# A change to a kernel

A Trainium2 kernel in raw Bass. Each change is traced through the code before it is run; then its result is given, and at the end why.

## The inputs

From the reference program:

~~~python
kernel_name = 'mk_seq_postln_d1_jaxref_r8_fe4c9a'
~~~

The reference program's inputs, by name, type and shape:

~~~text
L0_attn_X: float32 [32, 256, 128]
L0_attn_Wq: float32 [2, 8, 128, 16]
L0_attn_Wk: float32 [2, 8, 128, 16]
L0_attn_Wv: float32 [2, 8, 128, 16]
L0_attn_W_G: float32 [2, 128, 128]
L0_attn_W_O: float32 [2, 128, 128]
L0_attn_gn_w: float32 [2, 128]
L0_attn_gn_b: float32 [2, 128]
L0_attn_ln1_w: float32 [2, 128]
L0_attn_ln1_b: float32 [2, 128]
L0_attn_ln2_w: float32 [2, 128]
L0_attn_ln2_b: float32 [2, 128]
L0_attn_ffn_w1: float32 [2, 128, 512]
L0_attn_ffn_b1: float32 [2, 512]
L0_attn_ffn_w2: float32 [2, 512, 128]
L0_attn_ffn_b2: float32 [2, 128]
L0_ffn_ln_g: float32 [128]
L0_ffn_ln_b: float32 [128]
L0_ffn_wq: float32 [128, 128]
L0_ffn_wk: float32 [128, 128]
L0_ffn_wv: float32 [128, 128]
L0_ffn_wo: float32 [128, 128]
L0_ffn_gate_w: float32 [8, 128]
L0_ffn_w1: float32 [8, 128, 512]
L0_ffn_b1: float32 [8, 512]
L0_ffn_w2: float32 [8, 512, 128]
L0_ffn_b2: float32 [8, 128]
~~~

## The kernel

This version passes the check below. Parts that the changes do not touch are left out, as marked.

~~~python
from contextlib import ExitStack
import concourse.bass as bass
from concourse import mybir
F32 = mybir.dt.float32
BF16 = mybir.dt.bfloat16
ALU = mybir.AluOpType
ACT = mybir.ActivationFunctionType
AX = mybir.AxisListType
P = 128
D = 128
FFN = 512
NF = FFN // P
LAYERS = 2
SEQS, L = 32, 256
UNIT = 512
NC = UNIT // P
SPU = UNIT // L
UNITS = SEQS // SPU
# ... lines 19 to 26 stand in the diff
HEADS = SPU * RH
STACK_DMAS = 2 * TERMS
AH, AE = 32, 4
QUADS = 4
TILES = AH // QUADS
SLOT = 8
EXPERTS = 8
VW = 2 * AE
def flat(t):
    return t.rearrange("p a b -> p (a b)")
def layer_norm_stats(nc, dve, src, bn, mv, halves_done, halves_seen, done, count):
    for c in range(NC):
        last = nc.vector.bn_stats(bn[:, c], src[:, c])
    last.then_inc(halves_done, 1)
    dve.wait_ge(halves_done, count)
    dve.sem_inc(halves_seen, 1)
    for c in range(NC):
        last = nc.vector.bn_aggr(mv[:, c], bn[:, c])
    last.then_inc(done, 1)
# ... lines 46 to 50 left out
def normalise(nc, dve, src, dst, mv, rstd, rstd_done, count, done):
    dve.wait_ge(rstd_done, count)
    for c in range(NC):
        last = nc.vector.tensor_scalar(dst[:, c], src[:, c], mv[:, c, 0:1], rstd[:, c:c + 1],
                                       ALU.subtract, ALU.mult)
    last.then_inc(done, 1)
def retention_block(nc, bank, x1_all, X, Wq, Wk, Wv, W_G, W_O, gn_w, gn_b, ln1_w, ln1_b, ln2_w, ln2_b,
                    ffn_w1, ffn_b1, ffn_w2, ffn_b2, c_xpos, c_mask, c_ident):
    x_units = X.rearrange("(n s) (h p) d -> p n (s h) d", s=SPU, p=P)
    with ExitStack() as ctx:
        def sb(name, shape, dt=F32):
            return ctx.enter_context(nc.sbuf_tensor(name, shape, dt))
        def two(name, shape, dt=F32):
            return [sb(f"{name}{u}", shape, dt) for u in range(2)]
        used = []
        def sem(name):
            used.append(nc.alloc_semaphore(name))
            return used[-1]
        def sems(names):
            return [[sem(f"{n}_{u}") for u in range(2)] for n in names.split()]
# ... lines 71 to 99 left out
        part = two("part", [P, 2, PARTS, UNIT], BF16)
# ... lines 101 to 107 left out
        PB = 4
        prob = [[sb(f"prob{u}{i}", [P, 3, P]) for i in range(PB)] for u in range(2)]
# ... lines 110 to 115 left out
        stacks_free = sem("stacks_free")
        loaded, turned_w, padded = sem("weights_loaded"), sem("weights_turned"), sem("v_pad_zeroed")
# ... lines 118 to 124 left out
        part_done = [sems(f"{q}_part0 {q}_part1 {q}_part2") for q in "qk"]
        part_left = sems("q_left k_left")
        stacked, = sems("stacked")
        v_ready, tanh_done, gate_done, gates_done = sems("v_ready tanh_done gate_done gates_done")
# ... lines 129 to 138 left out
        def norm_count(it, l, second=0):
# ... lines 140 to 160 left out
        def _(sp):
            for dst, src in loads:
                with nc.allow_non_contiguous_dma("weights, once"):
                    sp.dma_start(dst, src).then_inc(loaded, 16)
            with sp.Fori(0, TURNS) as it:
# ... lines 166 to 171 left out
                for l in range(LAYERS):
                    n = sp.snap(it * LAYERS + (l + 1))
                    for u in range(2):
                        sp.wait_ge(pv_mm[u], (n - 1) * HEADS)
                        sp.sem_inc(stacks_free, 1)
                        for i, (stack, parts) in enumerate(((q_stack, Q_PART), (k_stack, K_PART))):
                            for p in range(PARTS):
                                sp.wait_ge(part_done[i][p][u], n)
                                for t in range(TERMS):
                                    if parts[t] == p:
                                        sp.dma_start(stack[u][t * RE:(t + 1) * RE], part[u][:, i, p]
                                                     ).then_inc(stacked[u], 16)
# ... lines 184 to 190 left out
        def _(pe):
# ... lines 192 to 215 left out
            with pe.Fori(0, TURNS) as it:
                for l in range(LAYERS):
# ... lines 218 to 238 left out
                    for u in range(2):
                        pe.wait_ge(stacked[u], n * (16 * STACK_DMAS))
                        pe.wait_ge(rotated[1][u], n)
                        pe.wait_ge(v_ready[u], n)
# ... lines 243 to 283 left out
        def _(act):
            act.wait_ge(loaded, all_loaded)
            act.wait_ge(padded, 1)
            with act.Fori(0, TURNS) as it:
                for l in range(LAYERS):
# ... lines 289 to 293 left out
                    for u in range(2):
                        act.wait_ge(stacked[u], (n - 1) * (16 * STACK_DMAS))
                        for i in range(2):
                            act.wait_ge(full[i][u], n)
                            nc.scalar.activation(part[u][:, i, 0], qk[u][:, i], ACT.Copy
                                                 ).then_inc(part_done[i][0][u], 1)
                    for u in range(2):
# ... lines 301 to 305 left out
                        a.then_inc(v_ready[u], 1)
# ... lines 307 to 314 left out
                    for u in range(2):
                        act.wait_ge(pv_mm[u], n * HEADS)
                        nc.scalar.activation(y[u][:], B(u, 1)[:], ACT.Copy).then_inc(y_done[u], 1)
# ... lines 318 to 322 left out
                    for u in range(2):
                        act.wait_ge(z_turn[u], n)
                        nc.scalar.activation(zT[u][:], B(u, 3)[:], ACT.Copy).then_inc(zT_done[u], 1)
# ... lines 326 to 363 left out
        def _(dve):
            dve.wait_ge(loaded, all_loaded)
            for l in range(LAYERS):
                for i in range(2):
                    src = wqk_raw[:, l, i].rearrange("p h e -> p e h")
# ... lines 369 to 378 left out
            with dve.Fori(0, TURNS) as it:
                for l in range(LAYERS):
                    n = it * LAYERS + (l + 1)
                    src = xin if l == 0 else res
# ... lines 383 to 391 left out
                    for u in range(2):
# ... lines 393 to 405 left out
                        for i in range(2):
                            dve.wait_ge(part_done[i][0][u], n)
                            nc.vector.tensor_tensor(qk[u][:, i], qk[u][:, i], part[u][:, i, 0], ALU.subtract
                                                    ).then_inc(part_left[i][u], 1)
                            dve.wait_ge(part_left[i][u], n)
                            nc.vector.tensor_copy(part[u][:, i, 1], qk[u][:, i]).then_inc(part_done[i][1][u], 1)
                            dve.wait_ge(part_done[i][1][u], n)
                            nc.vector.tensor_tensor(part[u][:, i, 2], qk[u][:, i], part[u][:, i, 1], ALU.subtract
                                                    ).then_inc(part_done[i][2][u], 1)
# ... lines 415 to 442 left out
                    for u in range(2):
                        dve.wait_ge(g_sd[u], n)
                        nc.vector.reciprocal(g_stat[u][:], g_sum[u][:]).then_inc(g_root[u], 1)
# ... lines 446 to 453 left out
                        nc.vector.scalar_tensor_tensor(flat(dev[u]), flat(gate_b[u]), 0.5, y[u][:], ALU.mult, ALU.add
                                                       ).then_inc(z_done[u], 1)
                    for u in range(2):
                        dve.wait_ge(o_mm[u], n)
                        nc.vector.tensor_tensor(flat(res[u]), B(u, 0)[:], flat(src[u]), ALU.add
# ... lines 459 to 461 left out
                    for u in range(2):
                        normalise(nc, dve, res[u], xh[u], mv[u], rstd[u], n_root[u], norm_count(it, l, 1), n2_done[u])
# ... lines 464 to 471 left out
                    dve.wait_ge(x_summed[u], it + 1)
                    layer_norm_stats(nc, dve, resb[u], bn[u], mv[u], n_half[u], n_seen[u], n_stat[u], norm_count(it, LAYERS))
# ... lines 474 to 490 stand in the diff
        def two(name, shape, dt=F32):
            return [sb(f"{name}{u}", shape, dt) for u in range(2)]
        sem = nc.alloc_semaphore
# ... lines 494 to 496 left out
        minus_one, zero = sb("minus_one", [P, 2, QUADS, TILES]), sb("zero", [P, 2, QUADS, TILES])
        g_s = sb("g_s", [P, 2])
        wqk_raw = sb("a_wqk_raw", [P, 2, D])
        wqk_p = sb("wqk_p", [P, 2, QUADS, AE, TILES])
        wv_s = sb("a_wv", [P, D])
        wo_p = sb("wo_p", [P, D])
        w1_s, w2_s = two("a_w1", [P, FFN]), two("a_w2", [P, NF, D])
        b1_s, b2_s = two("a_b1", [P, NF]), two("a_b2", [P, D])
        x_ln = sb("x_ln", [P, NC, D])
        bn, mv, var, rstd = sb("a_bn", [P, NC, 6]), sb("a_mv", [P, NC, 2]), sb("a_var", [P, NC]), sb("a_rstd", [P, NC])
        xh = sb("a_xh", [P, NC, D])
# ... lines 508 to 514 stand in the diff
        m_neg, m_left = sb("m_neg", [P, 2, QUADS, TILES]), sb("m_left", [P, 2, QUADS, TILES])
# ... lines 516 to 522 stand in the diff
        o_s, oT = sb("o_s", [P, NC, D]), sb("oT", [P, UNIT])
        hidden = sb("a_hidden", [P, NF, UNIT])
        y_s, y_out = sb("y_s", [P, NC, D]), sb("y_out", [P, NC, D])
        bn2, mv2, var2, rstd2 = (sb("a_bn2", [P, NC, 6]), sb("a_mv2", [P, NC, 2]), sb("a_var2", [P, NC]),
                                 sb("a_rstd2", [P, NC]))
        loaded, ready_dve, ready_pool = sem("a_loaded"), sem("a_ready_dve"), sem("a_ready_pool")
        x_ln_in, n_half, n_seen, n_stat, n_var, n_root, xh_done = map(sem, (
            "x_ln_in", "an_half", "an_seen", "an_stat", "an_var", "an_root", "xh_done"))
        x_turn, hT_done = sem("x_turn"), sem("hT_done")
# ... lines 532 to 538 stand in the diff
        m_neg_done, m_part0, m_left_done, m_part1, m_part2, m_turn, mT_done, m_in = map(sem, (
            "m_neg_done", "m_part0", "m_left_done", "m_part1", "m_part2", "m_turn", "mT_done", "m_in"))
        sums_inv, att_done, o_mm, x_res_in, o_done, o_turn, oT_done = map(sem, (
            "sums_inv", "att_done", "ao_mm", "x_res_in", "o_done", "o_turn", "oT_done"))
        w_in, f1_mm, gelu, f2_mm, x_b2_done, y_sum = map(sem, (
            "w_in", "af1_mm", "a_gelu", "af2_mm", "x_b2_done", "y_sum"))
        n2_half, n2_seen, n2_stat, n2_var, n2_root, y_ready, stored, sp_seen = map(sem, (
            "n2_half", "n2_seen", "n2_stat", "n2_var", "n2_root", "y_ready", "stored", "sp_seen"))
        W_DMAS = 4
        def wait(eng, s, n):
            if not isinstance(n, int) or n > 0:
                eng.wait_ge(s, n)
        def chunk(t, c):
# ... lines 552 to 557 stand in the diff
        loads = [(ident[:], c_ident), (wqk_raw[:, 0], wq), (wqk_raw[:, 1], wk), (wv_s[:], wv),
                 (g_s[:, 0:1], ln_g.rearrange("(p a) -> p a", a=1)), (g_s[:, 1:2], ln_b.rearrange("(p a) -> p a", a=1))]
        wo_rows = wo.rearrange("(t j d) n -> j d t n", j=QUADS, d=AE)
        for j in range(QUADS):
            for d in range(AE):
                r = (j * AE + d) * TILES
                loads.append((wo_p[r:r + TILES], wo_rows[j, d]))
# ... lines 565 to 567 left out
        def _(sp):
            for dst, src in loads:
                with nc.allow_non_contiguous_dma("weights, once"):
                    sp.dma_start(dst, src).then_inc(loaded, 16)
            def load_x_ln(p):
                p, n = sp.snap(p), sp.snap(p * 1)
                wait(sp, xh_done, n)
                sp.dma_start(x_ln[:].unsqueeze(1), x1_all[:, bass.ds(p, 1)]).then_inc(x_ln_in, 16)
            def load_x_res(p):
                p, n = sp.snap(p), sp.snap(p * 1)
                wait(sp, o_done, n)
                sp.sem_inc(sp_seen, 1)
                wait(sp, x_b2_done, n)
                sp.dma_start(x_res[:].unsqueeze(1), x1_all[:, bass.ds(p, 1)]).then_inc(x_res_in, 16)
            def load_expert(p, e, u):
                e = sp.snap(e)
                if u == 1 or not isinstance(p, int):
                    wait(sp, f2_mm, p - 1)
                    sp.sem_inc(sp_seen, 1)
                    wait(sp, x_b2_done, p - 1)
                    sp.sem_inc(sp_seen, 1)
                with nc.allow_non_contiguous_dma("bias by feature"):
                    sp.dma_start(w1_s[u][:].unsqueeze(1), w1.rearrange("e p n -> p e n")[:, bass.ds(e, 1)]
                                 ).then_inc(w_in, 16)
                    sp.dma_start(w2_s[u][:].unsqueeze(1), w2.rearrange("e (f p) n -> p e f n", p=P)[:, bass.ds(e, 1)]
                                 ).then_inc(w_in, 16)
                    sp.dma_start(b1_s[u][:].unsqueeze(1), b1.rearrange("e (f p) -> p e f", p=P)[:, bass.ds(e, 1)]
# ... lines 595 to 618 stand in the diff
                sp.sem_inc(sp_seen, 1)
                wait(sp, pv_out, (h + 1) * (TILES // 2))
# ... lines 621 to 627 stand in the diff
                sp.dma_start(out_units[:, bass.ds(p, 1)], y_out[:].unsqueeze(1)).then_inc(stored, 16)
            def slots(it, last):
                for k in range(SLOTS):
                    if k in MAX_AT and not (last and MAX_AT[k] > 3):
                        g = MAX_AT[k]
# ... lines 633 to 649 stand in the diff
                            spread_parts(it * 2 + 2 + u, u)
                    if k == F2_AT[0] + 3:
# ... lines 652 to 654 left out
            load_x_ln(0)
            load_expert(0, 0, 0)
# ... lines 657 to 663 stand in the diff
            sp.wait_ge(stored, 16 * UNITS)
        @block.tensor
        def _(pe):
            pe.wait_ge(loaded, all_loaded)
            pe.wait_ge(ready_dve, 1)
            pe.wait_ge(ready_pool, 1)
# ... lines 670 to 676 stand in the diff
            def prep_qk(p, i):
                wait(pe, hT_done, p + 1)
                if i == 1:
                    wait(pe, part_left[0], p + 1)
                nc.tensor.matmul(PREP[:], wqk_p[:, i].rearrange("p j d t -> p (j d t)"), hT[:], start=True, stop=True
                                 ).then_inc(qk_mm[i], 1)
            def prep_v(p):
                wait(pe, part_left[1], p + 1)
                for c in range(NC):
                    t = nc.tensor.matmul(chunk(PREP, c), chunk(hT, c), wv_s[:], start=True, stop=True)
# ... lines 687 to 692 stand in the diff
            def a_fill(it, a, f):
# ... lines 694 to 705 stand in the diff
                u, s, t = where(T)
# ... lines 707 to 719 stand in the diff
                wait(pe, b_exp, (n + 1) * FILLS)
                if T % 2 == 0:
                    wait(pe, pv_out, it * (SLOTS // 2) + T // 2)
                if t == 0 and s == 0:
                    wait(pe, v_ready, it * 2 + (T // PAIR_TILES + 1))
                for k in range(2):
                    for j in range(QUADS):
                        m = nc.tensor.matmul(PV_BANK[32 * j:32 * j + VW, (T % 2) * L:(T % 2 + 1) * L],
                                             v_ones[u][:, 2 * s + k, QUADS * t + j], prob[T % 2][:, k, j],
                                             start=(k == 0), stop=(k == 1), skip_group_check=True)
                m.then_inc(pv_mm, 1)
            def project(p):
                wait(pe, att_done, p * 2 + 2)
                wait(pe, y_sum, p)
                for c in range(NC):
                    t = nc.tensor.matmul(chunk(TAIL, c), chunk(att, c), wo_p[:], start=True, stop=True)
                t.then_inc(o_mm, 1)
            def turn_o(p):
                wait(pe, o_done, p + 1)
# ... lines 739 to 748 stand in the diff
                nc.tensor.matmul((PREP, TAIL)[f % 2][:], w1_s[u][:, f * P:(f + 1) * P], oT[:], start=True, stop=True
                                 ).then_inc(f1_mm, 1)
            def expert_out(p, u):
                wait(pe, gelu, (p + 1) * NF)
                for c in range(NC):
                    for f in range(NF):
                        t = nc.tensor.matmul(chunk(TAIL, c), chunk(hidden[:, f], c), w2_s[u][:, f],
                                             start=(f == 0), stop=(f == NF - 1))
                t.then_inc(f2_mm, 1)
            def slots(it, last):
                for k in range(SLOTS):
                    T, a = FIRST + k, FIRST + LEAD + k
                    for f in range(FILLS):
                        for u in range(2):
                            p = it * 2 + 2 + u
# ... lines 764 to 778 stand in the diff
                                project(p)
# ... lines 780 to 799 stand in the diff
                        if not (last and a >= SLOTS):
                            a_fill(it, a, f)
                        if f == 1 and not (last and T > SLOTS):
                            times_v(it, T - 1)
                    for u in range(2):
                        if k == F2_AT[u]:
                            expert_out(it * 2 + u, u)
            for p in range(2):
                prep_turn(p)
                prep_qk(p, 0)
# ... lines 810 to 818 stand in the diff
                    a_fill(0, T + LEAD, f)
                    if f == 1 and T >= 1:
# ... lines 821 to 825 left out
        def _(act):
# ... lines 827 to 829 left out
            def scale_hT(p):
                wait(act, x_turn, p + 1)
                nc.scalar.activation(hT[:], PREP[:], ACT.Identity, scale=g_s[:, 0:1], bias=g_s[:, 1:2]
# ... lines 833 to 839 stand in the diff
                wait(act, part_left[i], p + 1)
                nc.scalar.activation(part[:, i, 1], left[:], ACT.Copy).then_inc(part_done[i][1], 1)
            def keep_v(p, u):
                wait(act, v_mm, p + 1)
                wait(act, pv_mm, (p - 1) * PAIR_TILES)
                nc.scalar.activation(v_ones[u][:, :, :, 0:AE], PREP[:].rearrange("p (c h d) -> p c h d", c=NC, d=AE),
                                     ACT.Copy).then_inc(v_ready, 1)
            def keep_max(h):
                wait(act, m_in, h * (16 * QUADS))
                wait(act, m_turn, h + 1)
                nc.scalar.activation(mT[:], PREP[:, 0:L], ACT.Copy).then_inc(mT_done, 1)
            def exp(it, T, f):
                n = T * FILLS + f
                wait(act, b_mm, it * (SLOTS * FILLS) + (n + 1))
# ... lines 854 to 867 stand in the diff
                wait(act, f1_mm, p * NF)
                nc.scalar.activation(oT[:], TAIL[:], ACT.Copy).then_inc(oT_done, 1)
            def gelus(p, u):
                wait(act, f2_mm, p)
                for f in range(NF):
                    wait(act, f1_mm, p * NF + (f + 1))
                    nc.scalar.activation(hidden[:, f], (PREP, TAIL)[f % 2][:], ACT.Gelu, bias=b1_s[u][:, f:f + 1]
                                         ).then_inc(gelu, 1)
            def slots(it, last):
                for k in range(SLOTS):
                    T = FIRST + k
                    for u in range(2):
                        p = it * 2 + 2 + u
                        if not last:
                            if k == TURN_AT[u]:
                                scale_hT(p)
                            for i, at in enumerate((Q_AT, K_AT)):
                                if k == at[u]:
                                    first_part(p, i)
                            if k == V_AT[u]:
                                keep_v(p, u)
                        if k == OT_AT[u]:
                            keep_oT(it * 2 + u)
                        if k == F1_AT[u]:
                            gelus(it * 2 + u, u)
                    if k in MAX_AT and not (last and MAX_AT[k] > 3):
                        keep_max(it * 4 + MAX_AT[k])
                    for f in range(FILLS):
                        if not (last and T >= SLOTS):
                            exp(it, T, f)
                        if f == 1:
                            for u in range(2):
                                for i, at in enumerate((Q_AT, K_AT)):
                                    if k == at[u] and not last:
                                        second_part(it * 2 + 2 + u, i)
                        if f == 2 and T % 2 == 0 and not (last and T > SLOTS):
                            keep_pv(it, T - 1)
            for p in range(2):
                scale_hT(p)
                for i in range(2):
                    first_part(p, i)
# ... lines 909 to 916 stand in the diff
                    if f == 2 and T >= 1 and T % 2 == 0:
                        keep_pv(0, T - 1)
# ... lines 919 to 922 left out
        def _(pool):
# ... lines 924 to 934 left out
            def third_part(p, i):
                wait(pool, part_done[i][1], p + 1)
                nc.gpsimd.tensor_tensor(part[:, i, 2], left[:], part[:, i, 1], ALU.subtract
                                        ).then_inc(part_done[i][2], 1)
            def split_max(h, par):
                def parts(c):
                    return m_part[:, :, 0:PARTS * QUADS * TILES].rearrange(
                        "p q (j c t) -> p q j c t", j=QUADS, c=PARTS)[:, :, :, c]
                src = mx[par][:].rearrange("p q t j -> p q j t")
                wait(pool, a_max, (h + 1) * (TILES * FILLS))
                nc.gpsimd.tensor_tensor(m_neg[:], src, minus_one[:], ALU.mult).then_inc(m_neg_done, 1)
                wait(pool, m_turn, h)
                nc.gpsimd.tensor_tensor(parts(0), src, minus_one[:], ALU.mult).then_inc(m_part0, 1)
                wait(pool, m_neg_done, h + 1)
                wait(pool, m_part0, h + 1)
                nc.gpsimd.tensor_tensor(m_left[:], m_neg[:], parts(0), ALU.subtract).then_inc(m_left_done, 1)
                wait(pool, m_left_done, h + 1)
                nc.gpsimd.tensor_tensor(parts(1), m_left[:], zero[:], ALU.add).then_inc(m_part1, 1)
                wait(pool, m_part1, h + 1)
                nc.gpsimd.tensor_tensor(parts(2), m_left[:], parts(1), ALU.subtract).then_inc(m_part2, 1)
            def add_b2(p, u):
# ... lines 956 to 958 left out
                nc.gpsimd.tensor_tensor(x_b2[:], x_res[:], b2_s[u][:].unsqueeze(1).to_broadcast([P, NC, D]), ALU.add
                                        ).then_inc(x_b2_done, 1)
            def out_root(p):
                inverse_root(nc, pool, mv2, var2, rstd2, eps, minus_half, n2_stat, n2_var, n2_root, p + 1)
            def slots(it, last):
                for k in range(SLOTS):
                    if k in MAX_AT and not (last and MAX_AT[k] > 3):
                        split_max(it * 4 + MAX_AT[k], MAX_AT[k] % 2)
                    for u in range(2):
                        if not last:
                            p = it * 2 + 2 + u
                            if k == LN_AT[u]:
                                norm_root(p)
                            for i, at in enumerate((Q_AT, K_AT)):
                                if k == at[u]:
                                    third_part(p, i)
                        if k == O_AT[u] - 1:
                            add_b2(it * 2 + u, u)
                        if k == F2_AT[u]:
                            out_root(it * 2 + u)
            for p in range(2):
# ... lines 980 to 986 stand in the diff
        @block.vector
        def _(dve):
            dve.wait_ge(loaded, all_loaded)
            for u in range(2):
                nc.vector.memset(q_bd[u][:], 0.0)
                nc.vector.memset(k_dense[u][QROWS:P], 1.0)
            nc.vector.memset(PV_BANK[:], 0.0)
            nc.vector.tensor_copy(ident_bf[:], ident[:])
            for i in range(2):
                t = nc.vector.tensor_copy(wqk_p[:, i], wqk_raw[:, i].rearrange("p (t j d) -> p j d t", j=QUADS, d=AE))
# ... lines 997 to 1002 left out
            def norm_apply(p):
                wait(dve, x_turn, p)
                normalise(nc, dve, x_ln, xh, mv, rstd, n_root, p + 1, xh_done)
            def take_first_part(p, i):
                if i == 0:
                    wait(dve, part_done[1][2], p)
                else:
                    wait(dve, part_done[0][2], p + 1)
                wait(dve, part_done[i][0], p + 1)
                nc.vector.tensor_tensor(left[:], PREP[:], part[:, i, 0], ALU.subtract).then_inc(part_left[i], 1)
            def maxima(it, a, f):
                u, s, t = where(a)
                n = (it * SLOTS + a) * FILLS + f
                if t == 0 and f == 0:
                    wait(dve, m_left_done, it * 4 + (a // TILES - 1))
                wait(dve, a_mm, n + 1)
                q, j = f // 2, 2 * (f % 2)
                nc.vector.tensor_reduce(mx[s][:, q, t, j:j + 2], A_BANK[f % 2][:].rearrange("p (j k) -> p j k", j=2),
                                        AX.X, ALU.max).then_inc(a_max, 1)
            def attend_half(it, g):
                s, h, p = g % 2, it * 4 + g, it * 2 + g // 2
                c = slice(s * L, (s + 1) * L)
                wait(dve, pv_moved, (h + 1) * (16 * 2 * QUADS))
                nc.vector.reciprocal(att_r[:, c], att_d[:, c]).then_inc(sums_inv, 1)
                wait(dve, sums_inv, h + 1)
                wait(dve, o_mm, p)
                nc.vector.tensor_tensor(att[:, c], att_n[:, c], att_r[:, c], ALU.mult).then_inc(att_done, 1)
            def add_residual(p):
                wait(dve, o_mm, p + 1)
                wait(dve, x_res_in, (p + 1) * 16)
                wait(dve, o_turn, p)
                nc.vector.tensor_tensor(flat(o_s), TAIL[:], flat(x_res), ALU.add).then_inc(o_done, 1)
            def add_expert(p):
                wait(dve, f2_mm, p + 1)
                wait(dve, x_b2_done, p + 1)
                wait(dve, y_ready, p)
                nc.vector.tensor_tensor(flat(y_s), TAIL[:], flat(x_b2), ALU.add).then_inc(y_sum, 1)
                wait(dve, y_sum, p + 1)
                layer_norm_stats(nc, dve, y_s, bn2, mv2, n2_half, n2_seen, n2_stat, p + 1)
            def finish(p):
                wait(dve, stored, p * 16)
                normalise(nc, dve, y_s, y_out, mv2, rstd2, n2_root, p + 1, y_ready)
            def slots(it, last):
                for k in range(SLOTS):
                    a = FIRST + LEAD + k
                    for f in range(FILLS):
                        if not (last and a >= SLOTS):
                            maxima(it, a, f)
                        for u in range(2):
                            p = it * 2 + 2 + u
                            if not last:
                                if (k, f) == (LN_AT[u], 0):
                                    norm_stats(p)
                                if (k, f) == (LN_AT[u] + 1, 0):
                                    norm_apply(p)
                                for i, at in enumerate((Q_AT, K_AT)):
                                    if (k, f) == (at[u], 1):
                                        take_first_part(p, i)
                            p = it * 2 + u
                            if (k, f) == (O_AT[u], 1):
                                add_residual(p)
                            if (k, f) == (F2_AT[u], 3):
                                add_expert(p)
                            if k == F2_AT[u] + (1 - u) and f == 3:
                                finish(p)
                        if f == 3 and k in ATT_AT:
                            g = ATT_AT[k]
                            attend_half(it, g)
            for p in range(2):
                norm_stats(p)
                norm_apply(p)
                for i in range(2):
                    take_first_part(p, i)
            for T in range(-LEAD, FIRST):
                for f in range(FILLS):
                    maxima(0, T + LEAD, f)
# ... lines 1079 to 1081 left out
def build(nc, out, attn_in, ffn_in, c_xpos, c_mask, c_ident):
    with ExitStack() as ctx:
        bank = [ctx.enter_context(nc.psum_tensor(f"bank{i}", [P, 512], F32)) for i in range(8)]
        x1_all = ctx.enter_context(nc.sbuf_tensor("x1_all", [P, UNITS, NC, D], F32))
# ... lines 1086 to 1092 stand in the diff
    base = ((np.arange(0, RE, 2, dtype=np.float32) + np.float32(0.4 * RE)) / np.float32(1.4 * RE)).astype(np.float64)
    scale = base[None, :] ** (pos / np.float32(512.0)).astype(np.float64)[:, None]
# ... lines 1095 to 1099 left out
    decay = np.exp(log_gamma[:, None] * (np.arange(L) - L // 2)[None, :])
    out = np.zeros((4, RE, RH, L))
# ... lines 1102 to 1105 left out
    xpos = out.reshape(4, P, L).transpose(1, 0, 2).astype(np.float32)
    mask = (np.arange(P)[:, None] <= np.arange(P)[None, :]).astype(np.float32)
    return {"c_xpos": np.ascontiguousarray(xpos), "c_mask": mask, "c_ident": np.eye(P, dtype=np.float32)}
_A = ["X", "Wq", "Wk", "Wv", "W_G", "W_O", "gn_w", "gn_b", "ln1_w", "ln1_b", "ln2_w", "ln2_b",
      "ffn_w1", "ffn_b1", "ffn_w2", "ffn_b2"]
_F = ["ln_g", "ln_b", "wq", "wk", "wv", "wo", "w1", "b1", "w2", "b2"]
# ... lines 1112 to 1127 left out
~~~

## The check

Each version is built for the chip and then run in the instruction-level simulator with its race detector on. The run must end, and the outputs must be finite and agree with the reference within bounds. A version can fail by a data race, a semaphore race, a deadlock, NaN or inf, wrong values, a read of memory that it has not written, or a refusal by the build. The simulator fills memory that was never written with NaN and refuses most reads of bytes that still belong to an earlier tile.

## Change 1, to the kernel above

~~~diff
--- before.py
+++ after.py
@@ -19,8 +19,8 @@
 TURNS = UNITS // 2
 EPS = 1e-5
 PARTS = 3
-Q_PART = (0, 0, 1, 1, 0, 2)
-K_PART = (0, 1, 0, 1, 2, 0)
+Q_PART = (0, 0, 0, 1, 1, 2)
+K_PART = (0, 1, 2, 0, 1, 0)
 TERMS = len(Q_PART)
 RH, RE = 8, 16
 RROWS = TERMS * RE
@@ -474,17 +474,18 @@
                 for u in range(2):
                     normalise(nc, dve, resb[u], xh[u], mv[u], rstd[u], n_root[u], norm_count(it, LAYERS), x1_ready[u])
     return used
-def attention_block(nc, bank, x1_all, out, ln_g, ln_b, wq, wk, wv, wo, w1, b1, w2, b2, c_ident):
+def attention_block(nc, bank, x1_all, terms, out, ln_g, ln_b, wq, wk, wv, wo, w1, b1, w2, b2, c_ident):
     out_units = out.rearrange("(n s) (h p) d -> p n (s h) d", s=SPU, p=P)
     SLOTS = 2 * SPU * TILES
-    FIRST, LEAD = 6, 10
+    FIRST, LEAD = 10, 10
     FILLS = 4
     PAIR_TILES = SPU * TILES
     QROWS = AE * TERMS * QUADS
-    LN_AT, TURN_AT, Q_AT, K_AT, V_AT, PARTS_AT = (3, 18), (5, 20), (6, 21), (7, 22), (11, 27), (10, 26)
-    O_AT, OT_AT, F1_AT, F2_AT = (13, 29), (14, 30), (15, 31), (16, 31)
-    MAX_AT = {0: 1, 8: 2, 16: 3, 24: 4}
-    ATT_AT = {3: 0, 11: 1, 19: 2, 27: 3}
+    LN_AT, TURN_AT, Q_AT, K_AT, V_AT, PARTS_AT = (2, 17), (3, 19), (5, 21), (6, 22), (8, 24), (7, 23)
+    O_AT, OT_AT, F1_AT, F2_AT = (10, 26), (11, 27), (13, 29), (14, 30)
+    MAX_AT = {4: 2, 12: 3, 20: 4, 28: 5}
+    ATT_AT = {0: 0, 7: 1, 15: 2, 23: 3}
+    SPREAD_WRITES, SPREAD_READS = 6, 2 * QUADS
     with ExitStack() as ctx:
         def sb(name, shape, dt=F32):
             return ctx.enter_context(nc.sbuf_tensor(name, shape, dt))
@@ -508,7 +509,7 @@
         hT = sb("a_hT", [P, UNIT])
         left = sb("left", [P, UNIT])
         part = sb("a_part", [P, 2, PARTS, UNIT], BF16)
-        q_bd = two("q_bd", [P, TILES, QUADS, UNIT], BF16)
+        q_bd = two("q_bd", [P, QUADS, TILES, UNIT], BF16)
         k_dense = two("k_dense", [P, TILES, UNIT], BF16)
         v_ones = two("v_ones", [P, NC, AH, VW])
         mx = two("mx", [P, 2, TILES, QUADS])
@@ -516,7 +517,7 @@
         m_part = sb("m_part", [P, 2, P], BF16)
         mT = sb("mT", [P, L], BF16)
         prob = two("a_prob", [P, 2, QUADS, L])
-        pv_s = sb("pv_s", [P, TILES, L])
+        pv_s = two("pv_s", [P, TILES, L])
         att_n, att_d = sb("att_n", [P, UNIT]), sb("att_d", [P, UNIT])
         att_r, att = sb("att_r", [P, UNIT]), sb("att", [P, UNIT])
         x_res, x_b2 = sb("x_res", [P, NC, D]), sb("x_b2", [P, NC, D])
@@ -532,7 +533,7 @@
         qk_mm = [sem("aq_mm"), sem("ak_mm")]
         part_done = [[sem(f"a{q}_part{i}") for i in range(PARTS)] for q in "qk"]
         part_left = [sem("aq_left"), sem("ak_left")]
-        parts_free, stacked = sem("parts_free"), sem("a_stacked")
+        terms_out, stacked = sem("terms_out"), sem("a_stacked")
         v_mm, v_ready = sem("av_mm"), sem("av_ready")
         a_mm, a_max, b_mm, b_exp, pv_mm, pv_out, pv_moved = map(sem, (
             "a_mm", "a_max", "b_mm", "b_exp", "apv_mm", "pv_out", "pv_moved"))
@@ -552,6 +553,8 @@
             return t[:, c * P:(c + 1) * P]
         def where(T):
             return (T // PAIR_TILES) % 2, (T // TILES) % SPU, T % TILES
+        def b_bank(n):
+            return (n - FIRST * FILLS) % 3
         A_BANK = bank[0:2]
         B_BANK = bank[2:5]
         PV_BANK, PREP, TAIL = bank[5], bank[6], bank[7]
@@ -595,24 +598,32 @@
                                  ).then_inc(w_in, 16)
                     sp.dma_start(b2_s[u][:], b2[bass.ds(e, 1)].to_broadcast([P, D])).then_inc(w_in, 16)
             def spread_parts(p, u):
-                n = p + 1
+                wait(sp, stacked, p * (16 * SPREAD_READS))
+                sp.sem_inc(sp_seen, 1)
+                for part_of, i in ((Q_PART, 0), (K_PART, 1)):
+                    for c0, c1 in ((0, 3), (3, 5), (5, 6)):
+                        for q in range(part_of[c0], part_of[c1 - 1] + 1):
+                            wait(sp, part_done[i][q], p + 1)
+                            if q < part_of[c1 - 1]:
+                                sp.sem_inc(sp_seen, 1)
+                        dst = terms[i, c0:c1].rearrange("c r n -> r c n")
+                        if i == 0:
+                            src = part[:, 0, part_of[c0]].unsqueeze(1).to_broadcast([P, c1 - c0, UNIT])
+                        else:
+                            src = part[:, 1, 0:c1 - c0]
+                        sp.dma_start(dst, src).then_inc(terms_out, 16)
                 wait(sp, b_mm, (p - 1) * (PAIR_TILES * FILLS))
-                sp.sem_inc(parts_free, 1)
-                for i, parts in ((1, K_PART), (0, Q_PART)):
-                    for c in sorted(range(TERMS), key=lambda c: parts[c]):
-                        wait(sp, part_done[i][parts[c]], n)
-                        if i == 1:
-                            sp.dma_start(k_dense[u][c:QROWS:TERMS], part[:, 1, parts[c]]).then_inc(stacked, 16)
-                        else:
-                            for j in range(QUADS):
-                                r = QROWS // QUADS
-                                sp.dma_start(q_bd[u][r * j + c:r * (j + 1):TERMS, :, j],
-                                             part[32 * j:32 * (j + 1), 0, parts[c]]).then_inc(stacked, 16)
+                sp.sem_inc(sp_seen, 1)
+                wait(sp, terms_out, (p + 1) * (16 * SPREAD_WRITES))
+                r = QROWS // QUADS
+                for j in range(QUADS):
+                    for i, dst in ((1, k_dense[u][r * j:r * (j + 1)]), (0, q_bd[u][r * j:r * (j + 1), j])):
+                        sp.dma_start(dst, terms[i, :, 32 * j:32 * (j + 1)]).then_inc(stacked, 16)
             def spread_max(h, u, s):
                 wait(sp, mT_done, h + 1)
                 sp.sem_inc(sp_seen, 1)
                 for j in range(QUADS):
-                    sp.dma_start(q_bd[u][QROWS + PARTS * j:QROWS + PARTS * (j + 1), :, j, s * L:(s + 1) * L],
+                    sp.dma_start(q_bd[u][QROWS + PARTS * j:QROWS + PARTS * (j + 1), j, :, s * L:(s + 1) * L],
                                  mT[j * PARTS * TILES:(j + 1) * PARTS * TILES]).then_inc(m_in, 16)
             def collect(h, s):
                 wait(sp, att_done, h if s == 0 else h - 1)
@@ -621,7 +632,7 @@
                 for j in range(QUADS):
                     for k, dst in enumerate((att_n, att_d)):
                         sp.dma_start(dst[32 * j:32 * (j + 1), s * L:(s + 1) * L],
-                                     pv_s[32 * j + AE * k:32 * j + AE * (k + 1)]).then_inc(pv_moved, 16)
+                                     pv_s[s][32 * j + AE * k:32 * j + AE * (k + 1)]).then_inc(pv_moved, 16)
             def store(p):
                 p, n = sp.snap(p), sp.snap(p + 1)
                 wait(sp, y_ready, n)
@@ -633,17 +644,17 @@
                         spread_max(it * 4 + g, (g // 2) % 2, g % 2)
                     if k in ATT_AT:
                         collect(it * 4 + ATT_AT[k], ATT_AT[k] % 2)
-                    if k == 1 and not last:
+                    if k == 0 and not last:
                         load_x_ln(it * 2 + 2)
-                    if k == 16 and not last:
+                    if k == 15 and not last:
                         load_x_ln(it * 2 + 3)
-                    if k == 4:
+                    if k == 1:
+                        load_expert(it * 2 + 1, (it * 2 + 1) % EXPERTS, 1)
+                    if k == 6:
                         load_x_res(it * 2)
-                    if k == 20:
+                    if k == 21:
                         load_x_res(it * 2 + 1)
-                    if k == 4:
-                        load_expert(it * 2 + 1, (it * 2 + 1) % EXPERTS, 1)
-                    if k == 24 and not last:
+                    if k == 17 and not last:
                         load_expert(it * 2 + 2, (it * 2 + 2) % EXPERTS, 0)
                     for u in range(2):
                         if k == PARTS_AT[u] and not last:
@@ -657,7 +668,8 @@
             spread_parts(0, 0)
             load_x_ln(1)
             spread_parts(1, 1)
-            spread_max(0, 0, 0)
+            for h in range(2):
+                spread_max(h, 0, h)
             with sp.Fori(0, TURNS - 1) as it:
                 slots(it, False)
             slots(TURNS - 1, True)
@@ -670,7 +682,6 @@
             def prep_turn(p):
                 wait(pe, xh_done, p + 1)
                 wait(pe, v_ready, p)
-                wait(pe, mT_done, 1 if isinstance(p, int) and p == 2 else 0)
                 for c in range(NC):
                     t = nc.tensor.transpose(chunk(PREP, c), xh[:, c], ident[:])
                 t.then_inc(x_turn, 1)
@@ -687,6 +698,7 @@
                 t.then_inc(v_mm, 1)
             def turn_max(h):
                 wait(pe, m_part2, h + 1)
+                wait(pe, mT_done, h)
                 for q in range(2):
                     t = nc.tensor.matmul(chunk(PREP, q), m_part[:, q], ident_bf[:], start=True, stop=True)
                 t.then_inc(m_turn, 1)
@@ -694,12 +706,12 @@
                 u, s, t = where(a)
                 n = (it * SLOTS + a) * FILLS + f
                 if f == 0 and t == 0 and s == 0:
-                    wait(pe, stacked, (it * 2 + (a // PAIR_TILES + 1)) * (16 * TERMS * (1 + QUADS)))
+                    wait(pe, stacked, (it * 2 + (a // PAIR_TILES + 1)) * (16 * SPREAD_READS))
                 wait(pe, a_max, n - 1)
                 for i in range(2):
                     j = 2 * (f % 2) + i
                     q0 = s * L + (f // 2) * P
-                    m = nc.tensor.matmul(A_BANK[f % 2][:, i * L:(i + 1) * L], q_bd[u][0:QROWS, t, j, q0:q0 + P],
+                    m = nc.tensor.matmul(A_BANK[f % 2][:, i * L:(i + 1) * L], q_bd[u][0:QROWS, j, t, q0:q0 + P],
                                          k_dense[u][0:QROWS, t, s * L:(s + 1) * L], start=True, stop=True)
                 m.then_inc(a_mm, 1)
             def b_fill(it, T, f):
@@ -707,13 +719,12 @@
                 n = T * FILLS + f
                 if f == 0 and t == 0:
                     wait(pe, m_in, (it * 4 + (T // TILES + 1)) * (16 * QUADS))
-                prev = n - 2 if n >= FIRST * FILLS + 3 else min(n, FIRST * FILLS)
-                if n < 24:
-                    prev = n - 2
+                first = FIRST * FILLS
+                prev = first if first <= n < first + 3 else n - 2
                 wait(pe, b_exp, it * (SLOTS * FILLS) + prev)
                 j, k0 = 2 * (f % 2), s * L + (f // 2) * P
-                nc.tensor.matmul(B_BANK[n % 3][:], k_dense[u][:, t, k0:k0 + P],
-                                 q_bd[u][:, t, j:j + 2, s * L:(s + 1) * L], start=True, stop=True).then_inc(b_mm, 1)
+                nc.tensor.matmul(B_BANK[b_bank(n)][:], k_dense[u][:, t, k0:k0 + P],
+                                 q_bd[u][:, j:j + 2, t, s * L:(s + 1) * L], start=True, stop=True).then_inc(b_mm, 1)
             def times_v(it, T):
                 u, s, t = where(T)
                 n = it * SLOTS + T
@@ -739,10 +750,10 @@
                 for c in range(NC):
                     t = nc.tensor.transpose(chunk(TAIL, c), o_s[:, c], ident[:])
                 t.then_inc(o_turn, 1)
-            def expert_in(p, u, f, bank_read, n_read):
+            def expert_in(p, u, f, halves):
                 if f == 0:
                     wait(pe, w_in, (p + 1) * (16 * W_DMAS))
-                    wait(pe, bank_read, n_read)
+                    wait(pe, mT_done, halves)
                 wait(pe, oT_done, p + 1)
                 if f >= 2:
                     wait(pe, gelu, p * NF + (f - 1))
@@ -764,15 +775,13 @@
                             if f == 0 and not last:
                                 if k == TURN_AT[u]:
                                     wait(pe, mT_done, it * 4 + (2, 4)[u])
-                                    if u == 1:
-                                        wait(pe, gelu, it * (2 * NF) + 3)
                                     prep_turn(p)
                                 if k == Q_AT[u]:
+                                    wait(pe, mT_done, it * 4 + (3, 5)[u])
                                     prep_qk(p, 0)
                                 if k == K_AT[u]:
                                     prep_qk(p, 1)
                                 if k == V_AT[u]:
-                                    wait(pe, mT_done, it * 4 + (3, 5)[u])
                                     prep_v(p)
                             p = it * 2 + u
                             if f == 0 and k == O_AT[u]:
@@ -780,20 +789,12 @@
                             if f == 0 and k == OT_AT[u]:
                                 turn_o(p)
                             if k == F1_AT[u]:
-                                if last:
-                                    expert_in(p, u, f, mT_done, it * 4 + (3, 4)[u])
-                                else:
-                                    expert_in(p, u, f, v_ready, it * 2 + 3 + u)
+                                expert_in(p, u, f, it * 4 + (4, 4 if last else 6)[u])
                         if f == 0 and k in MAX_AT and not (last and MAX_AT[k] > 3):
-                            if k == 0:
-                                wait(pe, gelu, it * (2 * NF))
-                                wait(pe, mT_done, it * 4 + 1)
-                            if k == 8 and not last:
-                                wait(pe, part_left[1], it * 2 + 3)
-                            if k == 16:
-                                wait(pe, gelu, it * (2 * NF) + 3)
-                            if k == 24:
-                                wait(pe, part_left[1], it * 2 + 4)
+                            if k in (4, 20) and not last:
+                                wait(pe, hT_done, it * 2 + (3 if k == 4 else 4))
+                            if k in (12, 28) and not last:
+                                wait(pe, v_ready, it * 2 + (3 if k == 12 else 4))
                             turn_max(it * 4 + MAX_AT[k])
                         if not (last and T >= SLOTS):
                             b_fill(it, T, f)
@@ -810,9 +811,9 @@
                 prep_qk(p, 1)
                 prep_v(p)
             for T in range(-LEAD, FIRST):
-                if T + LEAD == TILES:
+                if T in (-2, 6):
                     wait(pe, v_ready, 2)
-                    turn_max(0)
+                    turn_max((T + 2) // TILES)
                 for f in range(FILLS):
                     if T >= 0:
                         b_fill(0, T, f)
@@ -833,7 +834,7 @@
                                      ).then_inc(hT_done, 1)
             def first_part(p, i):
                 if i == 0:
-                    wait(act, stacked, p * (16 * TERMS * (1 + QUADS)))
+                    wait(act, terms_out, p * (16 * SPREAD_WRITES))
                 wait(act, qk_mm[i], p + 1)
                 nc.scalar.activation(part[:, i, 0], PREP[:], ACT.Copy).then_inc(part_done[i][0], 1)
             def second_part(p, i):
@@ -854,14 +855,14 @@
                 if f == 0:
                     wait(act, pv_mm, it * SLOTS + (T - 1))
                 j = 2 * (f % 2)
-                nc.scalar.activation(prob[T % 2][:, f // 2, j:j + 2].rearrange("p j q -> p (j q)"), B_BANK[n % 3][:],
+                nc.scalar.activation(prob[T % 2][:, f // 2, j:j + 2].rearrange("p j q -> p (j q)"), B_BANK[b_bank(n)][:],
                                      ACT.Exp, scale=AE ** -0.5).then_inc(b_exp, 1)
             def keep_pv(it, T):
                 t = T % TILES
                 if t == 1:
-                    wait(act, pv_moved, (it * 4 + T // TILES) * (16 * 2 * QUADS))
+                    wait(act, pv_moved, (it * 4 + (T // TILES - 1)) * (16 * 2 * QUADS))
                 wait(act, pv_mm, it * SLOTS + (T + 1))
-                nc.scalar.activation(pv_s[:, t - 1:t + 1].rearrange("p t q -> p (t q)"), PV_BANK[:], ACT.Copy
+                nc.scalar.activation(pv_s[T // TILES % 2][:, t - 1:t + 1].rearrange("p t q -> p (t q)"), PV_BANK[:], ACT.Copy
                                      ).then_inc(pv_out, 1)
             def keep_oT(p):
                 wait(act, o_turn, p + 1)
@@ -909,8 +910,8 @@
                     second_part(p, i)
                 keep_v(p, p)
             for T in range(-LEAD, FIRST):
-                if T + LEAD == TILES:
-                    keep_max(0)
+                if T in (-2, 6):
+                    keep_max((T + 2) // TILES)
                 for f in range(FILLS):
                     if T >= 0:
                         exp(0, T, f)
@@ -980,7 +981,8 @@
                 norm_root(p)
                 for i in range(2):
                     third_part(p, i)
-            split_max(0, 0)
+            for h in range(2):
+                split_max(h, h)
             with pool.Fori(0, TURNS - 1) as it:
                 slots(it, False)
             slots(TURNS - 1, True)
@@ -1086,7 +1088,8 @@
         used = retention_block(nc, bank, x1_all, *attn_in, c_xpos, c_mask, c_ident)
         nc.clear_and_free_semaphores(used)
         nc.all_engine_barrier()
-        attention_block(nc, bank, x1_all, out, *ffn_in, c_ident)
+        terms = nc.dram_tensor("terms", [2, TERMS, P, UNIT], BF16, kind="Internal").ap()
+        attention_block(nc, bank, x1_all, terms, out, *ffn_in, c_ident)
 def constants():
     import numpy as np
     pos = np.arange(L, dtype=np.float32)
~~~

### Trace

1. Hunks in order.
- Term order of `Q_PART`/`K_PART`, shared by both blocks.
- Signature gains `terms`. `FIRST` goes 6→10, and all slot tables are renumbered.
- `q_bd` becomes [P, QUADS, TILES, UNIT]. `pv_s` is doubled.
- `parts_free` becomes `terms_out`. `b_bank` is new.
- `spread_parts` goes through DRAM. `spread_max` and `collect` use the new layouts.
- SP load slots move, and the prologue runs `spread_max` for h=0,1.
- PE: the waits of `prep_turn`, `turn_max`, `a_fill`, `b_fill` and `expert_in` change, as do the PREP guards.
- ACT: `first_part`, `exp` and `keep_pv` change. Pool: two prologue splits. `build` allocates `terms`.

2. Terms. Old pairs are (0,0),(0,1),(1,0),(1,1),(0,2),(2,0). New pairs are (0,0),(0,1),(0,2),(1,0),(1,1),(2,0). The set is the same. The retention loop still issues each t once, so its `stacked` count holds.

3. `spread_parts` data. For Q, ranges (0,3),(3,5),(5,6) need parts 0, 1, 2, each broadcast. For K they need parts 0..2, 0..1 and 0, and `part[:, 1, 0:c1 - c0]` gives exactly those. Six DMAs match `SPREAD_WRITES = 6`. Reading back, `terms[i, :, 32j:32j+32]` has 6·32·512 = 98304 elements, and the destination 24·8·512 = 98304. Row d·8+t of term c lands at row 4c+d, tile t, the same for q and k. Every byte of `terms` is written before `wait(sp, terms_out, (p + 1) * 96)` lets a read go.

4. Is `terms` rewritten while read? Before writing p, SP waits `stacked` at p·128, which is all 8 reads of each earlier p. Is `part` rewritten early? ACT waits `terms_out` at p·96 before `part[:, 0, 0]`. K's parts and the later parts follow that in ACT order or through `part_done`. Both are ordered.

5. `q_bd`/`k_dense` reuse. At k=7, p=2, SP waits `b_mm` 64, met by T=15 at k=5. The A matmuls of pair 2 start at a=32, k=12. For u=1, k=23 waits 128 (T=31, k=21), and A needs it at k=28. The index order `j, t` is changed at A, B and `spread_max` alike.

6. B banks. `b_bank(n)` is (n−40)%3. For n=40..42, prev=40 covers every earlier exp. Otherwise n−2 leaves banks n−1 and n−2 in use, and n is the third. The loop end n=167 has bank 127%3=1, and the next trip's n=40 has bank 0, with prev=40 waiting for all 160-per-trip predecessors including 167. Ordered.

7. PREP order on PE is turn 3, max 4, Q 5, K 6, V 8, max 12, F1 13, turn 19, max 20, Q 21, K 22, V 24, max 28, F1 29. After F1, `expert_out` waits `gelu` at (p+1)·NF before the next turn, which replaces the removed gelu waits. Max 4 waits `hT_done` it·2+3, Q 5 waits `mT_done` it·4+3, max 12 waits `v_ready` it·2+3, and F1 waits `mT_done` it·4+4. The second half has 4, 5, 4, 6 in the same places. No bank hazard shows.

8. `pv_s[h % 2]` is reused after `pv_moved` (h−1)·128, i.e. collect(h−2) finished. Can collect(h)'s increments meet attend_half(h−1)'s wait? In the loop, PE's later A fills follow DVE past that attend. In the last turn, A fills stop at k=11, and collect(3) waits only `att_done` h−1 and `pv_out`. The Trainium skill's DMA page says completion is not FIFO per issuing engine, so a mix is possible there in the last turn. This remains a possible fault, late in the run.

9. Space. Bytes per partition: q_bd 65536, k_dense 16384, v_ones 8192, mx and m tensors 2560, prob 16384, pv_s 16384, att 8192, x_res/x_b2 4096, hT/left 4096, part 6144, x_ln/xh 4096, o_s/oT 4096, hidden 8192, y 4096, w1/w2 8192, biases 1056, attention weights 3072, stats about 330, identities 768, x1_all 32768. That is about 214,630. The SBUF page gives 224 KiB active (229,376) and about 208 KiB (212,992) after the DMA scratch. The total exceeds the second and not the first. No printed line shows how much scratch this build reserves, so a refusal is possible and not settled.

10. Preparation slots, first trip it=0, u=0, p=2. `LN_AT[0]` is 2, so DVE runs `norm_apply(2)` at (3,0). `TURN_AT[0]` is 3, so PE runs `prep_turn(2)` at (3,0). Does each queue reach its partner's producer?
- PE at k=3, f=0: `prep_turn` comes first with `wait(pe, xh_done, p + 1)`, i.e. 3. Only later in the same f come `b_fill` and `a_fill(it, 23, 0)`.
- DVE at k=3, f=0: `maxima(it, 23, 0)` comes first with `wait(dve, a_mm, n + 1)`, n = 23·4 = 92, so 93. Only afterwards does `norm_apply(2)` raise `xh_done` to 3.

11. Can either wait be met otherwise? `xh_done` stands at 2 from the prologue, and `norm_apply` is its only producer. `a_mm` after `a_fill(22, 3)` is 92, and the 93rd increment is `a_fill(23, 0)`, behind PE's blocked wait. Nothing else raises either. PE waits for DVE and DVE waits for PE, whatever the timing. The old tables had apply at slot 4 and turn at 5, and u=1 still has 18 and 19. Only u=0 lost its slot of separation.

12. Does PE reach that point? At k=0..2 it does only fills and `times_v`. At k=3 `mT_done` must be 2, which the prologue's `keep_max(0)` and `keep_max(1)` give. DVE passes `attend_half(0)` at k=0 once collect(0) lands, and `norm_stats(2)` at (2,0) needs only the x load issued at k=0. Both queues therefore arrive at the cycle in the first turn.

13. Weighing. The cycle of steps 10 and 11 is certain on every schedule and comes in the first loop turn, ahead of the possible `pv_moved` mix of the last turn. The space total is the one thing that could come earlier, and it hangs on an unseen reservation. The forecast is a hang: PE on `xh_done` ≥ 3, DVE on `a_mm` ≥ 93.

Verdict before the run: it deadlocks (chance of passing: 3 in 100).

### Result

The version was refused by the build.

~~~text
AssertionError: ran out of SBUF while allocating tensor y_out (dt.float32[128, 4, 128]); need 2048B, have 256B (base=229088, top=229344)
  line 1127, in kernel: build(nc, out, [args[f"in_L0_attn_{s}"] for s in _A], [args[f"in_L0_ffn_{s}"] for s in _F],
  line 1092, in build: attention_block(nc, bank, x1_all, terms, out, *ffn_in, c_ident)
  line 526, in attention_block: y_s, y_out = sb("y_s", [P, NC, D]), sb("y_out", [P, NC, D])
  line 491, in sb: return ctx.enter_context(nc.sbuf_tensor(name, shape, dt))
~~~

## Trying a fix

The message says that `y_out` needs 2048 B and only 256 B remain (base=229088, top=229344). `pv_s = two("pv_s", [P, TILES, L])` sets it off: each copy takes 8·256·4 = 8192 B, so one copy puts the base at 220896. A repair must give back at least 1792 B, plus 160 B for `bn2`, `mv2`, `var2` and `rstd2`. One `pv_s` does so, and its old `pv_moved` wait must return with it; that wait also ends the count mix of step 8. The build stopped before the cycle of steps 10 and 11: PE's `prep_turn` at slot 3 waits for `norm_apply`, which follows `maxima` of that slot. Statistics at slot 1 put the apply at slot 2.

~~~diff
--- before.py
+++ after.py
@@ -482,5 +482,5 @@
     PAIR_TILES = SPU * TILES
     QROWS = AE * TERMS * QUADS
-    LN_AT, TURN_AT, Q_AT, K_AT, V_AT, PARTS_AT = (2, 17), (3, 19), (5, 21), (6, 22), (8, 24), (7, 23)
+    LN_AT, TURN_AT, Q_AT, K_AT, V_AT, PARTS_AT = (1, 17), (3, 19), (5, 21), (6, 22), (8, 24), (7, 23)
     O_AT, OT_AT, F1_AT, F2_AT = (10, 26), (11, 27), (13, 29), (14, 30)
     MAX_AT = {4: 2, 12: 3, 20: 4, 28: 5}
@@ -518,5 +518,5 @@
         mT = sb("mT", [P, L], BF16)
         prob = two("a_prob", [P, 2, QUADS, L])
-        pv_s = two("pv_s", [P, TILES, L])
+        pv_s = sb("pv_s", [P, TILES, L])
         att_n, att_d = sb("att_n", [P, UNIT]), sb("att_d", [P, UNIT])
         att_r, att = sb("att_r", [P, UNIT]), sb("att", [P, UNIT])
@@ -633,5 +633,5 @@
                     for k, dst in enumerate((att_n, att_d)):
                         sp.dma_start(dst[32 * j:32 * (j + 1), s * L:(s + 1) * L],
-                                     pv_s[s][32 * j + AE * k:32 * j + AE * (k + 1)]).then_inc(pv_moved, 16)
+                                     pv_s[32 * j + AE * k:32 * j + AE * (k + 1)]).then_inc(pv_moved, 16)
             def store(p):
                 p, n = sp.snap(p), sp.snap(p + 1)
@@ -861,7 +861,7 @@
                 t = T % TILES
                 if t == 1:
-                    wait(act, pv_moved, (it * 4 + (T // TILES - 1)) * (16 * 2 * QUADS))
+                    wait(act, pv_moved, (it * 4 + T // TILES) * (16 * 2 * QUADS))
                 wait(act, pv_mm, it * SLOTS + (T + 1))
-                nc.scalar.activation(pv_s[T // TILES % 2][:, t - 1:t + 1].rearrange("p t q -> p (t q)"), PV_BANK[:], ACT.Copy
+                nc.scalar.activation(pv_s[:, t - 1:t + 1].rearrange("p t q -> p (t q)"), PV_BANK[:], ACT.Copy
                                      ).then_inc(pv_out, 1)
             def keep_oT(p):
~~~

`y_out` then ends at 222944, and the 160 B of statistics fit. ACT's `keep_pv(9)` at slot 0 now waits for `collect(0)`, which SP issues at its slot 0 with no need of later work; slots 8, 16 and 24 follow collects at 7, 15 and 23. `norm_stats` at slot 1 needs only the load of slot 0. The risk left is a second hidden fault in the DRAM path or in lines left out, so a pass is likely but not sure. Chance of passing: 70 in 100.

The patched version passed the check.

The run confirms that the patched version fits and passes; it was not run on a chip. The patch cures both faults but gives up the second `pv_s`: in the loop, the first `keep_pv` of a half now waits for the collect just before it. No run tested the `LN_AT` hunk alone. The forecast's "needs only the load of slot 0" guesses at the body of `norm_stats`, which is left out.

## Why change 1 failed

The rule is a sum: all tensors live at once must fit in what the DMA scratch leaves of a partition. The Trainium skill's SBUF page gives about 208 KiB usable of 224 KiB on trn2. `terms` lies in DRAM and the new `q_bd` order keeps its size, so neither adds to the sum. Before the change, one `pv_s` left about 8 KiB free at `y_out`, which kept these lines safe.

The second fault has its own rule. Two in-order queues must not each wait for work that stands behind the other's wait. PE's preparation work at f=0 comes before its `a_fill`, and DVE's comes after its `maxima`, so DVE must produce at least one slot before PE consumes. The old table did, with the apply at slot 4 and the turn at 5.

On a chip. The build refuses this version, so no program exists and nothing reaches a chip.

The trace in hindsight. Step 9 reached the deciding sum and did not close it. It found "about 214,630" against 212,992 and then wrote "No printed line shows how much scratch this build reserves". The SBUF page states that 16 KiB is reserved, so the sum was already over by about 1,640 B. The message agrees: the tensors counted ahead of `y_out` come to about 212,400 B, and its base of 229088 lies about 16 KiB above that. The passing kernel, 8192 B smaller, came to about 206,440 B by the same count and so did not contradict this.

Step 13 named the space total as the one thing that could come earlier, yet forecast the run-time cycle. A fault in the build is met first, however certain the cycle is.

The cycle of steps 10 and 11 follows from the printed code, though the failing version never ran. The patched version has no such cycle, because its apply comes a slot before the turn. It has no `pv_moved` mix of step 8 either: `collect(h)` waits for `pv_out`, which now follows the full count of the collects before it.

Step 6 has a wrong figure: each loop turn adds 128 to `b_exp`, not 160. Its conclusion stands, because the wait at n=40 of the second turn is 128 + 40 = 168, which covers n=167.

To carry over. When a change adds to the SBUF use of a nearly full kernel, for instance by doubling a buffer, add every tensor live at once in bytes per partition and compare with 224 KiB less the 16 KiB scratch. An excess there is a build refusal and ranks ahead of any run-time fault.
